# A change to a kernel

A Trainium2 kernel in Tile. Each change is traced through the code before it is run; then its result is given, and at the end why.

## The kernel

This version passes the check below.

~~~python
from contextlib import ExitStack
import concourse.bass as bass
import concourse.tile as tile
from concourse import mybir
from concourse.masks import make_identity
from concourse._compat import with_exitstack
F32 = mybir.dt.float32
I32 = mybir.dt.int32
AF = mybir.ActivationFunctionType
ALU = mybir.AluOpType
AX = mybir.AxisListType
P = 128
GROUPS = 32
EPS = 1e-5
HEADS0, D0 = 4, 64
HEADS1, D1 = 8, 32
TB = 512
DEN_MAX = 1e25
RDEN_MAX = 1e20
class Later:
    def __init__(self):
        self.queue = []
    def after(self, steps, fn):
        self.queue.append([steps, fn])
    def tick(self):
        due = []
        for q in self.queue:
            q[0] -= 1
        due = [q for q in self.queue if q[0] <= 0]
        self.queue = [q for q in self.queue if q[0] > 0]
        for _, fn in due:
            fn()
    def flush(self):
        while self.queue:
            self.tick()
@with_exitstack
def kernel_body(
    ctx: ExitStack,
    tc: tile.TileContext,
    x: bass.AP,
    w_proj: bass.AP,
    b_proj: bass.AP,
    w_out: bass.AP,
    b_out: bass.AP,
    gn1_w: bass.AP,
    gn1_b: bass.AP,
    gn2_w: bass.AP,
    gn2_b: bass.AP,
    qkv_wT: bass.AP,
    proj_wT: bass.AP,
    proj_b: bass.AP,
    phys_bias: bass.AP,
    mlp_w1T: bass.AP,
    mlp_b1: bass.AP,
    mlp_w2T: bass.AP,
    mlp_b2: bass.AP,
    out: bass.AP,
):
    nc = tc.nc
    B, C, S = x.shape
    HID = mlp_w1T.shape[1]
    CC = C // P
    SB = S // P
    NT = S // TB
    HC = HID // P
    GSZ = C // GROUPS
    const = ctx.enter_context(tc.tile_pool(name="const", bufs=1))
    wp = const.tile([P, CC, 3, HEADS0, D0], F32, name="wp")
    for t in (1, 0, 2):
        for cc in range(CC):
            nc.scalar.dma_start(
                wp[:, cc, t],
                w_proj[cc * P : (cc + 1) * P, :].rearrange(
                    "p (h t d) -> p t h d", t=3, d=D0
                )[:, t],
            )
    bp = b_proj.rearrange("(g i t d) -> i t d g", i=2, t=3, d=D0)
    bqk = const.tile([P, 2, HEADS0 // 2], F32, name="bqk")
    for i in range(2):
        for t in range(2):
            nc.gpsimd.dma_start(bqk[i * D0 : (i + 1) * D0, t, :], bp[i, t])
    bv = const.tile([P, HEADS0, D0], F32, name="bv")
    nc.gpsimd.dma_start(
        bv,
        b_proj.rearrange("(h t d) -> t h d", t=3, d=D0)[2].partition_broadcast(P),
    )
    pb = const.tile([P, HEADS1], F32, name="pb")
    nc.gpsimd.dma_start(pb, phys_bias.partition_broadcast(P))
    def load_vec(v, n, name):
        t = const.tile([P, n], F32, name=name)
        nc.gpsimd.dma_start(t, v.rearrange("(c p) -> p c", p=P))
        return t
    bo = load_vec(b_out, CC, "bo")
    g1w = load_vec(gn1_w, CC, "g1w")
    g1b = load_vec(gn1_b, CC, "g1b")
    g2w = load_vec(gn2_w, CC, "g2w")
    g2b = load_vec(gn2_b, CC, "g2b")
    pjb = load_vec(proj_b, CC, "pjb")
    m1b = load_vec(mlp_b1, HC, "m1b")
    m2b = load_vec(mlp_b2, CC, "m2b")
    def load_mat(w, name):
        k, n = w.shape
        t = const.tile([P, k // P, n], F32, name=name)
        nc.scalar.dma_start(t, w.rearrange("(c p) n -> p c n", p=P))
        return t
    wo = load_mat(w_out, "wo")
    wq = load_mat(qkv_wT, "wq")
    wpj = load_mat(proj_wT, "wpj")
    w1 = load_mat(mlp_w1T, "w1")
    w2 = load_mat(mlp_w2T, "w2")
    ident = const.tile([P, P], F32, name="ident")
    make_identity(nc, ident)
    gind = const.tile([P, P // GSZ], F32, name="gind")
    nc.vector.tensor_reduce(
        gind, ident.rearrange("p (g j) -> p g j", j=GSZ), AX.X, ALU.add
    )
    gavg = const.tile([P, P // GSZ, GSZ], F32, name="gavg")
    nc.vector.tensor_scalar(
        gavg,
        gind.unsqueeze(2).to_broadcast([P, P // GSZ, GSZ]),
        1.0 / GSZ,
        None,
        ALU.mult,
    )
    gavg = gavg.rearrange("p g j -> p (g j)")
    mhalf = const.tile([P, CC], F32, name="mhalf")
    nc.gpsimd.memset(mhalf, -0.5)
    ones = const.tile([P, D0], F32, name="ones")
    nc.gpsimd.memset(ones, 1.0)
    ebias = const.tile([P, HEADS1], F32, name="ebias")
    nc.scalar.activation(ebias, pb, AF.Exp)
    eones = const.tile([P, HEADS1, D1], F32, name="eones")
    nc.vector.tensor_copy(eones, ebias.unsqueeze(2).to_broadcast([P, HEADS1, D1]))
    in_range = const.tile([P, 1], I32, name="in_range")
    with ExitStack() as first:
        first_pass(
            first, tc, x, out,
            dict(
                wp=wp, bqk=bqk, bv=bv, pb=pb, bo=bo, g1w=g1w, g1b=g1b, g2w=g2w,
                g2b=g2b, pjb=pjb, m1b=m1b, m2b=m2b, wo=wo, wq=wq, wpj=wpj, w1=w1,
                w2=w2, ident=ident, gavg=gavg, mhalf=mhalf, ones=ones, eones=eones,
                in_range=in_range,
            ),
        )
    good = nc.values_load(in_range[0:1, 0:1], min_val=0, max_val=1)
    with tc.If(good == 0):
        with ExitStack() as again:
            general_pass(
                again, tc, x, out,
                dict(
                    wp=wp, bqk=bqk, bv=bv, pb=pb, bo=bo, g1w=g1w, g1b=g1b, g2w=g2w,
                    g2b=g2b, pjb=pjb, m1b=m1b, m2b=m2b, wo=wo, wq=wq, wpj=wpj, w1=w1,
                    w2=w2, ident=ident, gavg=gavg, mhalf=mhalf,
                ),
            )
def first_pass(ctx, tc, x, out, k):
    nc = tc.nc
    B, C, S = x.shape
    CC, SB, NT = C // P, S // P, S // TB
    HC = k["w1"].shape[2] // P
    later = Later()
    act = ctx.enter_context(tc.tile_pool(name="act", bufs=1))
    work = ctx.enter_context(tc.tile_pool(name="work", bufs=2))
    small = ctx.enter_context(tc.tile_pool(name="small", bufs=4))
    ps_s = ctx.enter_context(
        tc.tile_pool(name="ps_s", bufs=3, space=bass.MemoryType.PSUM)
    )
    ps_a = ctx.enter_context(
        tc.tile_pool(name="ps_a", bufs=2, space=bass.MemoryType.PSUM)
    )
    def wide(name):
        return ps_s.tile([P, 2, TB], F32, tag="s", name=name)
    def bank(name):
        return ps_a.tile([P, TB], F32, tag="acc", name=name)
    blocks = 2 * B * NT * CC
    dsum = act.tile([P, blocks], F32, name="dsum")
    rsum = act.tile([P, blocks], F32, name="rsum")
    block = iter(range(blocks))
    def load_x(b):
        t = act.tile([P, CC, S], F32, tag="x", name=f"x_{b}", bufs=3)
        for cc in range(CC):
            nc.sync.dma_start(t[:, cc, :], x[b, cc * P : (cc + 1) * P, :])
        return t
    def attention(layer, b, D, qT, kT, v_of, ones_of, scale, project):
        key = f"{layer}_{b}"
        G = P // D
        pairs = G // 2
        kbs = 2 // pairs
        items = [(t, c) for t in range(NT) for c in range(CC)]
        steps = SB // kbs
        res = act.tile([P, CC, S], F32, tag="res", name=f"res_{key}")
        accs, held, sums = {}, {}, {}
        pending = None
        def scores(i, j):
            t, c = items[i]
            es = []
            for kb in range(j * kbs, (j + 1) * kbs):
                s = [wide(f"s_{key}_{i}_{kb}_{n}") for n in range(pairs)]
                for g in range(G):
                    nc.tensor.matmul(
                        s[g // 2][:, g % 2, :],
                        kT[g * D : (g + 1) * D, c, kb * P : (kb + 1) * P],
                        qT[g * D : (g + 1) * D, c, t * TB : (t + 1) * TB],
                        start=True,
                        stop=True,
                    )
                for n in range(pairs):
                    e = work.tile(
                        [P, 2, TB], F32, tag="e", name=f"e_{key}_{i}_{kb}_{n}", bufs=7
                    )
                    nc.scalar.activation(e, s[n], AF.Exp, scale=scale)
                    es.append((kb, n, e))
            return i, j, es
        def weigh(i, j, es):
            t, c = items[i]
            if j == 0:
                accs[i] = bank(f"acc_{key}_{i}")
            for kb, n, e in es:
                for m in range(2):
                    g = 2 * n + m
                    nc.tensor.matmul(
                        accs[i][g * D : (g + 1) * D, :],
                        v_of(c * G + g, kb),
                        e[:, m, :],
                        start=(kb == 0),
                        stop=(kb == SB - 1),
                    )
            for kb, n, e in es:
                if kb == 0:
                    held[i, n] = e
                    continue
                if kb == 1:
                    sums[i, n] = work.tile(
                        [P, 2, TB], F32, tag="es", name=f"es_{key}_{i}_{n}", bufs=4
                    )
                nc.vector.tensor_add(
                    sums[i, n], held.pop((i, n)) if kb == 1 else sums[i, n], e
                )
            if j == steps - 1:
                r = res[:, c, t * TB : (t + 1) * TB]
                nc.scalar.copy(r, accs.pop(i))
                later.after(1, lambda: normalise(i, r))
        def normalise(i, r):
            t, c = items[i]
            den = bank(f"den_{key}_{i}")
            for g in range(G):
                nc.tensor.matmul(
                    den[g * D : (g + 1) * D, :],
                    ones_of(c * G + g),
                    sums[i, g // 2][:, g % 2, :],
                    start=True,
                    stop=True,
                )
            rden = work.tile([P, TB], F32, tag="rden", name=f"rden_{key}_{i}", bufs=2)
            at = next(block)
            nc.vector.reciprocal(rden, den)
            for src, dst in ((den, dsum), (rden, rsum)):
                copy = work.tile([P, TB], F32, tag="copy", name=f"copy_{key}_{i}", bufs=1)
                nc.scalar.activation(
                    copy, src, AF.Identity, accum_out=dst[:, at : at + 1]
                )
            nc.vector.tensor_mul(r, r, rden)
            if c == CC - 1:
                later.after(2, lambda: project(t, res))
        for i in range(len(items)):
            for j in range(steps):
                now = scores(i, j)
                if pending:
                    weigh(*pending)
                pending = now
                yield
        weigh(*pending)
        yield
    def out_proj(key, w, nk, src, bias, xs, t, stats):
        ps = wide(f"{key}_{t}")
        for co in range(CC):
            for kc in range(nk):
                nc.tensor.matmul(
                    ps[:, co, :],
                    w[:, kc, co * P : (co + 1) * P],
                    src(kc),
                    start=(kc == 0),
                    stop=(kc == nk - 1),
                )
        for co in range(CC):
            y = xs[:, co, t * TB : (t + 1) * TB]
            nc.vector.scalar_tensor_tensor(
                y, ps[:, co, :], bias[:, co : co + 1], y, ALU.add, ALU.add
            )
            if stats is not None:
                nc.vector.bn_stats(stats[:, co, t, :], y)
    def group_norm(key, src, stats, gw, gb, y):
        st = {}
        def means():
            mv = small.tile([P, CC, 2], F32, tag="mv", name=f"mv_{key}")
            for cc in range(CC):
                nc.vector.bn_aggr(mv[:, cc, :], stats[:, cc].rearrange("p t k -> p (t k)"))
            mean_c = small.tile([P, CC], F32, tag="mean_c", name=f"mean_c_{key}")
            nc.vector.tensor_copy(mean_c, mv[:, :, 0])
            st.update(mv=mv, mean_c=mean_c)
            later.after(1, variances)
        def variances():
            ps = bank(f"gm_{key}")
            nc.tensor.matmul(ps[:, :CC], k["gavg"], st["mean_c"], start=True, stop=True)
            mean = small.tile([P, CC], F32, tag="mean", name=f"mean_{key}")
            nc.vector.tensor_copy(mean, ps[:, :CC])
            dv = small.tile([P, CC], F32, tag="dv", name=f"dv_{key}")
            nc.vector.tensor_sub(dv, st["mean_c"], mean)
            sq = small.tile([P, CC], F32, tag="sq", name=f"sq_{key}")
            nc.vector.tensor_mul(sq, dv, dv)
            tv = small.tile([P, CC], F32, tag="tv", name=f"tv_{key}")
            nc.vector.tensor_add(tv, sq, st["mv"][:, :, 1])
            st.update(mean=mean, tv=tv)
            later.after(1, apply)
        def apply():
            ps = bank(f"gv_{key}")
            nc.tensor.matmul(ps[:, :CC], k["gavg"], st["tv"], start=True, stop=True)
            ve = small.tile([P, CC], F32, tag="ve", name=f"ve_{key}")
            nc.vector.tensor_scalar(ve, ps[:, :CC], EPS, None, ALU.add)
            rstd = small.tile([P, CC], F32, tag="rstd", name=f"rstd_{key}")
            nc.gpsimd.tensor_tensor(rstd, ve, k["mhalf"], ALU.pow)
            a = small.tile([P, CC], F32, tag="ga", name=f"ga_{key}")
            nc.vector.tensor_mul(a, rstd, gw)
            ma = small.tile([P, CC], F32, tag="gma", name=f"gma_{key}")
            nc.vector.tensor_mul(ma, st["mean"], a)
            c = small.tile([P, CC], F32, tag="gc", name=f"gc_{key}")
            nc.vector.tensor_sub(c, gb, ma)
            for t in range(NT):
                sl = slice(t * TB, (t + 1) * TB)
                for cc in range(CC):
                    nc.vector.tensor_scalar(
                        y[:, cc, sl], src[:, cc, sl],
                        a[:, cc : cc + 1], c[:, cc : cc + 1], ALU.mult, ALU.add,
                    )
        means()
    def qkv(key, D, src, weights, b_qk, b_v, v_op, qT, kT, v_dst):
        def qk(ch, which, dst):
            ps = wide(f"qk_{key}_{ch}_{which}")
            for t in range(NT):
                for cc in range(CC):
                    nc.tensor.matmul(
                        ps[:, t, :],
                        weights(cc, which)[:, ch * P : (ch + 1) * P],
                        src[:, cc, t * TB : (t + 1) * TB],
                        start=(cc == 0),
                        stop=(cc == CC - 1),
                    )
            d = dst[:, ch, :].rearrange("p (t s) -> p t s", t=NT)
            if b_qk is None:
                nc.scalar.copy(d, ps)
            else:
                nc.scalar.activation(
                    d, ps, AF.Identity, bias=b_qk[:, which, ch : ch + 1]
                )
        def v(half):
            ps = wide(f"v_{key}_{half}")
            n = SB // 2
            for i in range(n):
                sb = half * n + i
                o = ps[:, i // 2, (i % 2) * C : (i % 2 + 1) * C]
                for cc in range(CC):
                    nc.tensor.matmul(
                        o,
                        src[:, cc, sb * P : (sb + 1) * P],
                        weights(cc, 2),
                        start=(cc == 0),
                        stop=(cc == CC - 1),
                    )
            H = C // D
            nc.vector.tensor_tensor(
                v_dst[:, half * n : (half + 1) * n],
                ps.rearrange("p a (b h d) -> p (a b) h d", b=2, d=D),
                b_v.unsqueeze(1).to_broadcast([P, n, H, D]),
                v_op,
            )
        qk(0, 1, kT)
        yield
        qk(0, 0, qT)
        yield
        v(0)
        yield
        v(1)
        yield
        for ch in range(1, CC):
            qk(ch, 1, kT)
            yield
            qk(ch, 0, qT)
            yield
    def qkv_0(b, xb):
        q = act.tile([P, CC, S], F32, tag="q0", name=f"q0_{b}")
        kk = act.tile([P, CC, S], F32, tag="k0", name=f"k0_{b}")
        v = act.tile([P, SB, HEADS0, D0], F32, tag="v0", name=f"v0_{b}")
        return (q, kk, v), qkv(
            f"a{b}", D0, xb,
            lambda cc, which: k["wp"][:, cc, which].rearrange("p h d -> p (h d)"),
            k["bqk"], k["bv"], ALU.add, q, kk, v,
        )
    def qkv_1(b, xn):
        q = act.tile([P, CC, S], F32, tag="q1", name=f"q1_{b}")
        kk = act.tile([P, CC, S], F32, tag="k1", name=f"k1_{b}")
        v = act.tile([P, SB, HEADS1, D1], F32, tag="v1", name=f"v1_{b}")
        return (q, kk, v), qkv(
            f"b{b}", D1, xn,
            lambda cc, which: k["wq"][:, cc, which * C : (which + 1) * C],
            None, k["eones"], ALU.mult, q, kk, v,
        )
    def attention_0(b, qkv_tiles, xb, norm):
        q, kk, v = qkv_tiles
        stats = small.tile([P, CC, NT, 6], F32, tag="st0", name=f"st0_{b}", bufs=2)
        def project(t, res):
            out_proj(
                f"o{b}", k["wo"], CC,
                lambda kc: res[:, kc, t * TB : (t + 1) * TB],
                k["bo"], xb, t, stats,
            )
            if t == NT - 1:
                norm(stats)
        return attention(
            "a", b, D0, q, kk, lambda h, kb: v[:, kb, h], lambda h: k["ones"],
            float(D0) ** -0.5, project,
        )
    def attention_1(b, qkv_tiles, xb, norm):
        q, kk, v = qkv_tiles
        stats = small.tile([P, CC, NT, 6], F32, tag="st1", name=f"st1_{b}", bufs=2)
        def project(t, res):
            out_proj(
                f"j{b}", k["wpj"], CC,
                lambda kc: res[:, kc, t * TB : (t + 1) * TB],
                k["pjb"], xb, t, stats,
            )
            if t == NT - 1:
                norm(stats)
        return attention(
            "b", b, D1, q, kk, lambda h, kb: v[:, kb, h], lambda h: k["eones"][:, h],
            float(D1) ** -0.5, project,
        )
    def mlp(b, xb, hn):
        gs = {}
        def hidden(t):
            for hp in range(HC // 2):
                ps = wide(f"m1_{b}_{t}_{hp}")
                for n in range(2):
                    hc = 2 * hp + n
                    for cc in range(CC):
                        nc.tensor.matmul(
                            ps[:, n, :],
                            k["w1"][:, cc, hc * P : (hc + 1) * P],
                            hn[:, cc, t * TB : (t + 1) * TB],
                            start=(cc == 0),
                            stop=(cc == CC - 1),
                        )
                    g = work.tile([P, TB], F32, tag="g", name=f"g_{b}_{t}_{hc}", bufs=9)
                    nc.scalar.activation(
                        g, ps[:, n, :], AF.Gelu, bias=k["m1b"][:, hc : hc + 1]
                    )
                    gs[t, hc] = g
        def reduce(t, co, half):
            n = TB // 2
            ps = wide(f"m2_{b}_{t}_{co}_{half}")[:, 0, :n]
            for hc in range(HC):
                nc.tensor.matmul(
                    ps,
                    k["w2"][:, hc, co * P : (co + 1) * P],
                    gs[t, hc][:, half * n : (half + 1) * n],
                    start=(hc == 0),
                    stop=(hc == HC - 1),
                )
            y = xb[:, co, t * TB + half * n : t * TB + (half + 1) * n]
            nc.vector.scalar_tensor_tensor(
                y, ps, k["m2b"][:, co : co + 1], y, ALU.add, ALU.add
            )
            if half:
                nc.sync.dma_start(
                    out[b, co * P : (co + 1) * P, t * TB : (t + 1) * TB],
                    xb[:, co, t * TB : (t + 1) * TB],
                )
        pieces = []
        for t in range(NT):
            pieces.append(lambda t=t: hidden(t))
            for co in range(CC):
                for half in range(2):
                    pieces.append(lambda t=t, co=co, half=half: reduce(t, co, half))
        return pieces
    def run(stage, fill=None):
        for n, _ in enumerate(stage):
            later.tick()
            for piece in (fill or {}).get(n, ()):
                piece()
    def normed(name):
        return act.tile([P, CC, S], F32, tag="gn", name=name, bufs=2)
    FILL = (1, 2, 6, 9, 12, 15, 16, 20, 23, 27)
    xs = {0: load_x(0)}
    tiles0, stage = qkv_0(0, xs[0])
    run(stage)
    pieces = []
    for b in range(B):
        if b + 1 < B:
            xs[b + 1] = load_x(b + 1)
        xn = normed(f"xn_{b}")
        run(
            attention_0(
                b, tiles0, xs[b],
                lambda st, b=b, xn=xn: group_norm(
                    f"g{b}", xs[b], st, k["g1w"], k["g1b"], xn
                ),
            )
        )
        if b + 1 < B:
            tiles0, stage = qkv_0(b + 1, xs[b + 1])
            run(stage)
        else:
            for piece in pieces[:5]:
                piece()
                later.tick()
            pieces = pieces[5:]
        later.flush()
        tiles1, stage = qkv_1(b, xn)
        run(stage)
        hn = normed(f"hn_{b}")
        run(
            attention_1(
                b, tiles1, xs[b],
                lambda st, b=b, hn=hn: group_norm(
                    f"h{b}", xs[b], st, k["g2w"], k["g2b"], hn
                ),
            ),
            {at: [piece] for at, piece in zip(FILL, pieces)},
        )
        pieces = mlp(b, xs[b], hn)
    later.flush()
    for piece in pieces:
        piece()
    ok = small.tile([P, 2], F32, name="ok", bufs=1)
    for j, (what, most) in enumerate(((dsum, DEN_MAX), (rsum, RDEN_MAX))):
        top = small.tile([P, 1], F32, tag="top", name=f"top_{j}")
        nc.vector.tensor_reduce(top, what, AX.X, ALU.add)
        nc.vector.tensor_scalar(ok[:, j : j + 1], top, most, None, ALU.is_le)
    both = small.tile([P, 1], F32, name="both", bufs=1)
    nc.vector.tensor_mul(both, ok[:, 0:1], ok[:, 1:2])
    row = bank("ok_row")
    nc.tensor.transpose(row[0:1, :P], both, k["ident"])
    least = small.tile([P, 1], F32, name="least", bufs=1)
    nc.vector.tensor_reduce(least[0:1], row[0:1, :P], AX.X, ALU.min)
    nc.vector.tensor_copy(k["in_range"][0:1], least[0:1])
def general_pass(ctx, tc, x, out, k):
    nc = tc.nc
    B, C, S = x.shape
    CC, SB, NT, QT = C // P, S // P, S // TB, TB // P
    HC = k["w1"].shape[2] // P
    act = ctx.enter_context(tc.tile_pool(name="g_act", bufs=1))
    work = ctx.enter_context(tc.tile_pool(name="g_work", bufs=2))
    small = ctx.enter_context(tc.tile_pool(name="g_small", bufs=2))
    ps_s = ctx.enter_context(
        tc.tile_pool(name="g_ps_s", bufs=2, space=bass.MemoryType.PSUM)
    )
    ps_m = ctx.enter_context(
        tc.tile_pool(name="g_ps_m", bufs=4, space=bass.MemoryType.PSUM)
    )
    pbs = small.tile([P, HEADS1], F32, name="pbs", bufs=1)
    nc.vector.tensor_scalar(pbs, k["pb"], float(D1) ** 0.5, None, ALU.mult)
    def mm_tile(name):
        return ps_m.tile([P, TB], F32, tag="mm", name=name)
    def attention(key, H, D, qA, kA, vA, scale, bias, resT):
        nb = H // qA.shape[1]
        per = P // D
        for t in range(NT):
            tb = slice(t * TB, (t + 1) * TB)
            for h in range(H):
                lo, sl = (h % nb) * 64, h // nb
                nm = small.tile([P, QT], F32, tag="nm", name=f"nm_{key}_{t}_{h}")
                for j in range(QT):
                    qb = t * QT + j
                    s = ps_s.tile([P, NT, TB], F32, tag="s", name=f"m_{key}_{t}_{h}_{j}")
                    for u in range(NT):
                        nc.tensor.matmul(
                            s[:, u, :],
                            qA[lo : lo + D, sl, qb * P : (qb + 1) * P],
                            kA[lo : lo + D, sl, u * TB : (u + 1) * TB],
                            start=True,
                            stop=True,
                        )
                    nc.vector.tensor_reduce(
                        nm[:, j : j + 1], s, AX.XY, ALU.max, negate=True
                    )
                row = mm_tile(f"row_{key}_{t}_{h}")
                for j in range(QT):
                    nc.tensor.transpose(
                        row[0:1, j * P : (j + 1) * P], nm[:, j : j + 1], k["ident"]
                    )
                d = qA[lo + D : lo + D + 1, sl, tb]
                if bias is None:
                    nc.vector.tensor_copy(d, row[0:1, :])
                else:
                    nc.vector.tensor_scalar(
                        d, row[0:1, :], pbs[0:1, h : h + 1], None, ALU.subtract
                    )
                acc = mm_tile(f"acc_{key}_{t}_{h}")
                for kb in range(SB):
                    s = ps_s.tile([P, NT, TB], F32, tag="s", name=f"w_{key}_{t}_{h}_{kb}")
                    nc.tensor.matmul(
                        s[:, 0, :],
                        kA[lo : lo + D + 1, sl, kb * P : (kb + 1) * P],
                        qA[lo : lo + D + 1, sl, tb],
                        start=True,
                        stop=True,
                    )
                    e = work.tile([P, TB], F32, tag="e", name=f"e_{key}_{t}_{h}_{kb}")
                    nc.scalar.activation(
                        e, s[:, 0, :], AF.Exp, scale=scale,
                        bias=0.0 if bias is None else bias[:, h : h + 1],
                    )
                    nc.tensor.matmul(
                        acc[: 2 * D, :],
                        vA[:, kb, h].rearrange("p o d -> p (o d)"),
                        e,
                        start=(kb == 0),
                        stop=(kb == SB - 1),
                    )
                rden = work.tile([P, TB], F32, tag="rden", name=f"rden_{key}_{t}_{h}")
                nc.vector.reciprocal(rden[:D, :], acc[D : 2 * D, :])
                r0 = (h % per) * D
                nc.vector.tensor_mul(
                    resT[r0 : r0 + D, h // per, tb], acc[:D, :], rden[:D, :]
                )
    def out_proj(key, w, nk, src, bias, xs, t, stats):
        for co in range(CC):
            ps = mm_tile(f"{key}_{t}_{co}")
            for kc in range(nk):
                nc.tensor.matmul(
                    ps,
                    w[:, kc, co * P : (co + 1) * P],
                    src(kc),
                    start=(kc == 0),
                    stop=(kc == nk - 1),
                )
            y = xs[:, co, t * TB : (t + 1) * TB]
            nc.vector.scalar_tensor_tensor(
                y, ps, bias[:, co : co + 1], y, ALU.add, ALU.add
            )
            if stats is not None:
                nc.vector.bn_stats(stats[:, co, t, :], y)
    def group_norm(key, src, stats, gw, gb):
        def tiny(name):
            return small.tile([P, CC], F32, tag=name, name=f"{name}_{key}")
        mv = small.tile([P, CC, 2], F32, tag="mv", name=f"mv_{key}")
        for cc in range(CC):
            nc.vector.bn_aggr(mv[:, cc, :], stats[:, cc].rearrange("p t k -> p (t k)"))
        mean_c, mean, dv, sq, tv = (tiny(n) for n in ("mean_c", "mean", "dv", "sq", "tv"))
        ve, rstd, a, ma, c = (tiny(n) for n in ("ve", "rstd", "a", "ma", "c"))
        nc.vector.tensor_copy(mean_c, mv[:, :, 0])
        ps = mm_tile(f"gm_{key}")
        nc.tensor.matmul(ps[:, :CC], k["gavg"], mean_c, start=True, stop=True)
        nc.vector.tensor_copy(mean, ps[:, :CC])
        nc.vector.tensor_sub(dv, mean_c, mean)
        nc.vector.tensor_mul(sq, dv, dv)
        nc.vector.tensor_add(tv, sq, mv[:, :, 1])
        ps2 = mm_tile(f"gv_{key}")
        nc.tensor.matmul(ps2[:, :CC], k["gavg"], tv, start=True, stop=True)
        nc.vector.tensor_scalar(ve, ps2[:, :CC], EPS, None, ALU.add)
        nc.gpsimd.tensor_tensor(rstd, ve, k["mhalf"], ALU.pow)
        nc.vector.tensor_mul(a, rstd, gw)
        nc.vector.tensor_mul(ma, mean, a)
        nc.vector.tensor_sub(c, gb, ma)
        y = act.tile([P, CC, S], F32, tag="gn", name=f"gn_{key}")
        for cc in range(CC):
            nc.vector.tensor_scalar(
                y[:, cc, :], src[:, cc, :],
                a[:, cc : cc + 1], c[:, cc : cc + 1], ALU.mult, ALU.add,
            )
        return y
    def qkv(key, H, D, src, weights, b_qk, b_v):
        nb, per = (1, 2) if D == 64 else (2, 4)
        qA = act.tile([P, H // nb, S], F32, tag="qA", name=f"qA_{key}")
        kA = act.tile([P, H // nb, S], F32, tag="kA", name=f"kA_{key}")
        vA = act.tile([P, SB, H, 2, D], F32, tag="vA", name=f"vA_{key}")
        for i in range(nb):
            nc.gpsimd.memset(kA[i * 64 + D : i * 64 + D + 1], 1.0)
        nc.gpsimd.memset(vA[:, :, :, 1, :], 1.0)
        for ch in range(CC):
            for which, dst in ((0, qA), (1, kA)):
                for t in range(NT):
                    ps = mm_tile(f"qk_{key}_{ch}_{which}_{t}")
                    for cc in range(CC):
                        nc.tensor.matmul(
                            ps,
                            weights(cc, which)[:, ch * P : (ch + 1) * P],
                            src[:, cc, t * TB : (t + 1) * TB],
                            start=(cc == 0),
                            stop=(cc == CC - 1),
                        )
                    for i in range(per):
                        h = ch * per + i
                        lo = (h % nb) * 64
                        d = dst[lo : lo + D, h // nb, t * TB : (t + 1) * TB]
                        p = ps[i * D : (i + 1) * D, :]
                        if b_qk is None:
                            nc.vector.tensor_copy(d, p)
                        else:
                            bias = b_qk[i * D : (i + 1) * D, which, ch : ch + 1]
                            nc.vector.tensor_scalar(d, p, bias, None, ALU.add)
        for sb in range(SB):
            ps = mm_tile(f"v_{key}_{sb}")
            for cc in range(CC):
                nc.tensor.matmul(
                    ps[:, :C],
                    src[:, cc, sb * P : (sb + 1) * P],
                    weights(cc, 2),
                    start=(cc == 0),
                    stop=(cc == CC - 1),
                )
            psv = ps[:, :C].rearrange("p (h d) -> p h d", d=D)
            if b_v is None:
                nc.vector.tensor_copy(vA[:, sb, :, 0, :], psv)
            else:
                nc.vector.tensor_tensor(vA[:, sb, :, 0, :], psv, b_v, ALU.add)
        return qA, kA, vA
    with tc.For_i(0, B, 1) as b:
        xb = act.tile([P, CC, S], F32, tag="x", name="gx")
        nc.sync.dma_start(
            xb, x[bass.ds(b, 1)].rearrange("o (c p) s -> p (o c) s", p=P)
        )
        res = act.tile([P, CC, S], F32, tag="res", name="gres")
        st = small.tile([P, CC, NT, 6], F32, tag="st", name="gst0")
        attention(
            "ga", HEADS0, D0,
            *qkv(
                "ga", HEADS0, D0, xb,
                lambda cc, which: k["wp"][:, cc, which].rearrange("p h d -> p (h d)"),
                k["bqk"], k["bv"],
            ),
            float(D0) ** -0.5, None, res,
        )
        for t in range(NT):
            out_proj(
                "go", k["wo"], CC, lambda kc: res[:, kc, t * TB : (t + 1) * TB],
                k["bo"], xb, t, st,
            )
        xn = group_norm("gg", xb, st, k["g1w"], k["g1b"])
        res1 = act.tile([P, CC, S], F32, tag="res", name="gres1")
        st1 = small.tile([P, CC, NT, 6], F32, tag="st", name="gst1")
        attention(
            "gb", HEADS1, D1,
            *qkv(
                "gb", HEADS1, D1, xn,
                lambda cc, which: k["wq"][:, cc, which * C : (which + 1) * C],
                None, None,
            ),
            float(D1) ** -0.5, k["pb"], res1,
        )
        for t in range(NT):
            out_proj(
                "gj", k["wpj"], CC, lambda kc: res1[:, kc, t * TB : (t + 1) * TB],
                k["pjb"], xb, t, st1,
            )
        hn = group_norm("gh", xb, st1, k["g2w"], k["g2b"])
        for t in range(NT):
            g = act.tile([P, HC, TB], F32, tag="g", name=f"gg_{t}")
            for hc in range(HC):
                ps = mm_tile(f"gm1_{t}_{hc}")
                for cc in range(CC):
                    nc.tensor.matmul(
                        ps,
                        k["w1"][:, cc, hc * P : (hc + 1) * P],
                        hn[:, cc, t * TB : (t + 1) * TB],
                        start=(cc == 0),
                        stop=(cc == CC - 1),
                    )
                nc.scalar.activation(
                    g[:, hc, :], ps, AF.Gelu, bias=k["m1b"][:, hc : hc + 1]
                )
            out_proj("gm2", k["w2"], HC, lambda kc: g[:, kc, :], k["m2b"], xb, t, None)
        nc.sync.dma_start(
            out[bass.ds(b, 1)].rearrange("o (c p) s -> p (o c) s", p=P), xb
        )
def kernel(**inputs):
    import numpy as _np
    import concourse.bacc as _bacc
    import concourse.tile as _tile
    from concourse import mybir as _mybir
    from concourse.bass_utils import run_bass_kernel_spmd as _run
    x = _np.asarray(inputs["x"])
    B, C, H, W = x.shape
    given = {"x": x.reshape(B, C, H * W)}
    for name in (
        "L0_conv_w_proj", "L0_conv_b_proj", "L0_conv_w_out", "L0_conv_b_out",
        "L1_conv_gn1_w", "L1_conv_gn1_b", "L1_conv_gn2_w", "L1_conv_gn2_b",
        "L1_conv_qkv_w", "L1_conv_proj_w", "L1_conv_proj_b", "L1_conv_phys_bias",
        "L1_conv_mlp_w1", "L1_conv_mlp_b1", "L1_conv_mlp_w2", "L1_conv_mlp_b2",
    ):
        a = _np.asarray(inputs[name])
        if name in ("L1_conv_qkv_w", "L1_conv_proj_w", "L1_conv_mlp_w1", "L1_conv_mlp_w2"):
            a = a.T
        elif name == "L1_conv_phys_bias":
            a = a.reshape(-1)
        given[name] = a
    nc = _bacc.Bacc("TRN2", target_bir_lowering=False, num_devices=1)
    arrays, args = {}, []
    for name, a in given.items():
        a = _np.ascontiguousarray(a)
        arrays[f"in_{name}_dram"] = a
        args.append(nc.dram_tensor(f"in_{name}_dram", a.shape, _mybir.dt.from_np(a.dtype), kind="ExternalInput").ap())
    args.append(nc.dram_tensor("out_0_dram", (B, C, H * W), F32, kind="ExternalOutput").ap())
    with _tile.TileContext(nc) as tc:
        kernel_body(tc, *args)
    r = _run(nc, [arrays], core_ids=[0])
    return r.results[0]["out_0_dram"].reshape(B, C, H, W)
~~~

## The check

Each version is built for the chip and then run in the instruction-level simulator with its race detector on. The run must end, and the outputs must be finite and agree with the reference within bounds. A version can fail by a data race, a semaphore race, a deadlock, NaN or inf, wrong values, a read of memory that it has not written, or a refusal by the build. The simulator fills memory that was never written with NaN and refuses most reads of bytes that still belong to an earlier tile. Tile gives a tile its slot at its first write; tiles of one tag take their slots in the order in which the code first writes them, while other ready work may be reordered; a deadlock over slots is found when the kernel is built.

## Change 1, to the kernel above

~~~diff
--- before.py
+++ after.py
@@ -184,62 +184,90 @@
     def attention(layer, b, D, qT, kT, v_of, ones_of, scale, project):
         key = f"{layer}_{b}"
         G = P // D
-        pairs = G // 2
-        kbs = 2 // pairs
+        H2 = TB // 2
         items = [(t, c) for t in range(NT) for c in range(CC)]
-        steps = SB // kbs
+        steps = []
+        if G == 2:
+            blocks_ = [(i, kb, None) for i in range(len(items)) for kb in range(SB)]
+            steps = [blocks_[n : n + 3] for n in range(0, len(blocks_), 3)]
+        else:
+            for i in range(0, len(items), 2):
+                two = [(i + n, kb) for n in range(2) for kb in range(SB)]
+                for n in range(0, len(two), 3):
+                    if n + 3 > len(two):
+                        steps.append([(*u, None) for u in two[n:]])
+                        continue
+                    steps.append([(*two[n], None), (*two[n + 1], 0)])
+                    steps.append([(*two[n + 1], 1), (*two[n + 2], None)])
         res = act.tile([P, CC, S], F32, tag="res", name=f"res_{key}")
         accs, held, sums = {}, {}, {}
-        pending = None
-        def scores(i, j):
+        def scores(i, kb, part):
             t, c = items[i]
-            es = []
-            for kb in range(j * kbs, (j + 1) * kbs):
-                s = [wide(f"s_{key}_{i}_{kb}_{n}") for n in range(pairs)]
-                for g in range(G):
+            name = f"{key}_{i}_{kb}_{part}"
+            nq = TB if part is None else H2
+            q0 = t * TB + (part or 0) * H2
+            per = 2 * TB // nq
+            out = []
+            tiles = [
+                wide(f"s_{name}_{n}").rearrange("p a b -> p (a b)").rearrange(
+                    "p (g q) -> p g q", q=nq
+                )
+                for n in range(G // per)
+            ]
+            for g in range(G):
+                nc.tensor.matmul(
+                    tiles[g // per][:, g % per, :],
+                    kT[g * D : (g + 1) * D, c, kb * P : (kb + 1) * P],
+                    qT[g * D : (g + 1) * D, c, q0 : q0 + nq],
+                    start=True,
+                    stop=True,
+                )
+            for n, s in enumerate(tiles):
+                e = work.tile([P, 2, TB], F32, tag="e", name=f"e_{name}_{n}", bufs=8)
+                e = e.rearrange("p a b -> p (a b)").rearrange("p (g q) -> p g q", q=nq)
+                nc.scalar.activation(e, s, AF.Exp, scale=scale)
+                out.append((n * per, e))
+            return (i, kb, part), out
+        def weigh(at, es):
+            i, kb, part = at
+            t, c = items[i]
+            sl = slice(0, TB) if part is None else slice(part * H2, (part + 1) * H2)
+            if kb == 0:
+                accs[i] = bank(f"acc_{key}_{i}")
+            for g0, e in es:
+                for m in range(e.shape[1]):
+                    g = g0 + m
                     nc.tensor.matmul(
-                        s[g // 2][:, g % 2, :],
-                        kT[g * D : (g + 1) * D, c, kb * P : (kb + 1) * P],
-                        qT[g * D : (g + 1) * D, c, t * TB : (t + 1) * TB],
-                        start=True,
-                        stop=True,
-                    )
-                for n in range(pairs):
-                    e = work.tile(
-                        [P, 2, TB], F32, tag="e", name=f"e_{key}_{i}_{kb}_{n}", bufs=7
-                    )
-                    nc.scalar.activation(e, s[n], AF.Exp, scale=scale)
-                    es.append((kb, n, e))
-            return i, j, es
-        def weigh(i, j, es):
-            t, c = items[i]
-            if j == 0:
-                accs[i] = bank(f"acc_{key}_{i}")
-            for kb, n, e in es:
-                for m in range(2):
-                    g = 2 * n + m
-                    nc.tensor.matmul(
-                        accs[i][g * D : (g + 1) * D, :],
+                        accs[i][g * D : (g + 1) * D, sl],
                         v_of(c * G + g, kb),
                         e[:, m, :],
                         start=(kb == 0),
                         stop=(kb == SB - 1),
                     )
-            for kb, n, e in es:
-                if kb == 0:
-                    held[i, n] = e
-                    continue
-                if kb == 1:
-                    sums[i, n] = work.tile(
-                        [P, 2, TB], F32, tag="es", name=f"es_{key}_{i}_{n}", bufs=4
-                    )
-                nc.vector.tensor_add(
-                    sums[i, n], held.pop((i, n)) if kb == 1 else sums[i, n], e
-                )
-            if j == steps - 1:
+            if kb == 0:
+                held[i] = es
+            else:
+                if i not in sums:
+                    sums[i] = work.tile(
+                        [P, 4, TB], F32, tag="es", name=f"es_{key}_{i}", bufs=2
+                    )
+                for g0, e in es:
+                    n = e.shape[1]
+                    if kb > 1:
+                        d = sums[i][:, g0 : g0 + n, sl]
+                        nc.vector.tensor_add(d, d, e)
+                    else:
+                        for h0, h in held[i]:
+                            if g0 <= h0 < g0 + n:
+                                nc.vector.tensor_add(
+                                    sums[i][:, h0 : h0 + 2, sl],
+                                    h[:, :, sl],
+                                    e[:, h0 - g0 : h0 - g0 + 2, :],
+                                )
+            if kb == SB - 1 and part != 0:
                 r = res[:, c, t * TB : (t + 1) * TB]
                 nc.scalar.copy(r, accs.pop(i))
-                later.after(1, lambda: normalise(i, r))
+                later.after(2, lambda: normalise(i, r))
         def normalise(i, r):
             t, c = items[i]
             den = bank(f"den_{key}_{i}")
@@ -247,29 +275,32 @@
                 nc.tensor.matmul(
                     den[g * D : (g + 1) * D, :],
                     ones_of(c * G + g),
-                    sums[i, g // 2][:, g % 2, :],
+                    sums[i][:, g, :],
                     start=True,
                     stop=True,
                 )
             rden = work.tile([P, TB], F32, tag="rden", name=f"rden_{key}_{i}", bufs=2)
+            nc.vector.reciprocal(rden, den)
+            nc.vector.tensor_mul(r, r, rden)
+            later.after(2, lambda: guard(i, den, rden))
+            if c == CC - 1:
+                later.after(2, lambda: project(t, res))
+        def guard(i, den, rden):
             at = next(block)
-            nc.vector.reciprocal(rden, den)
             for src, dst in ((den, dsum), (rden, rsum)):
                 copy = work.tile([P, TB], F32, tag="copy", name=f"copy_{key}_{i}", bufs=1)
                 nc.scalar.activation(
                     copy, src, AF.Identity, accum_out=dst[:, at : at + 1]
                 )
-            nc.vector.tensor_mul(r, r, rden)
-            if c == CC - 1:
-                later.after(2, lambda: project(t, res))
-        for i in range(len(items)):
-            for j in range(steps):
-                now = scores(i, j)
-                if pending:
-                    weigh(*pending)
-                pending = now
-                yield
-        weigh(*pending)
+        pending = []
+        for step in steps:
+            now = [scores(*u) for u in step]
+            for p in pending:
+                weigh(*p)
+            pending = now
+            yield
+        for p in pending:
+            weigh(*p)
         yield
     def out_proj(key, w, nk, src, bias, xs, t, stats):
         ps = wide(f"{key}_{t}")
@@ -373,19 +404,13 @@
                 b_v.unsqueeze(1).to_broadcast([P, n, H, D]),
                 v_op,
             )
-        qk(0, 1, kT)
-        yield
-        qk(0, 0, qT)
-        yield
-        v(0)
-        yield
-        v(1)
-        yield
+        pieces = [
+            lambda: qk(0, 1, kT), lambda: qk(0, 0, qT), lambda: v(0), lambda: v(1)
+        ]
         for ch in range(1, CC):
-            qk(ch, 1, kT)
-            yield
-            qk(ch, 0, qT)
-            yield
+            pieces.append(lambda ch=ch: qk(ch, 1, kT))
+            pieces.append(lambda ch=ch: qk(ch, 0, qT))
+        return pieces
     def qkv_0(b, xb):
         q = act.tile([P, CC, S], F32, tag="q0", name=f"q0_{b}")
         kk = act.tile([P, CC, S], F32, tag="k0", name=f"k0_{b}")
@@ -436,24 +461,23 @@
         )
     def mlp(b, xb, hn):
         gs = {}
-        def hidden(t):
-            for hp in range(HC // 2):
-                ps = wide(f"m1_{b}_{t}_{hp}")
-                for n in range(2):
-                    hc = 2 * hp + n
-                    for cc in range(CC):
-                        nc.tensor.matmul(
-                            ps[:, n, :],
-                            k["w1"][:, cc, hc * P : (hc + 1) * P],
-                            hn[:, cc, t * TB : (t + 1) * TB],
-                            start=(cc == 0),
-                            stop=(cc == CC - 1),
-                        )
-                    g = work.tile([P, TB], F32, tag="g", name=f"g_{b}_{t}_{hc}", bufs=9)
-                    nc.scalar.activation(
-                        g, ps[:, n, :], AF.Gelu, bias=k["m1b"][:, hc : hc + 1]
-                    )
-                    gs[t, hc] = g
+        def hidden(t, hp):
+            ps = wide(f"m1_{b}_{t}_{hp}")
+            for n in range(2):
+                hc = 2 * hp + n
+                for cc in range(CC):
+                    nc.tensor.matmul(
+                        ps[:, n, :],
+                        k["w1"][:, cc, hc * P : (hc + 1) * P],
+                        hn[:, cc, t * TB : (t + 1) * TB],
+                        start=(cc == 0),
+                        stop=(cc == CC - 1),
+                    )
+                g = work.tile([P, TB], F32, tag="g", name=f"g_{b}_{t}_{hc}", bufs=9)
+                nc.scalar.activation(
+                    g, ps[:, n, :], AF.Gelu, bias=k["m1b"][:, hc : hc + 1]
+                )
+                gs[t, hc] = g
         def reduce(t, co, half):
             n = TB // 2
             ps = wide(f"m2_{b}_{t}_{co}_{half}")[:, 0, :n]
@@ -476,7 +500,8 @@
                 )
         pieces = []
         for t in range(NT):
-            pieces.append(lambda t=t: hidden(t))
+            for hp in range(HC // 2):
+                pieces.append(lambda t=t, hp=hp: hidden(t, hp))
             for co in range(CC):
                 for half in range(2):
                     pieces.append(lambda t=t, co=co, half=half: reduce(t, co, half))
@@ -484,15 +509,18 @@
     def run(stage, fill=None):
         for n, _ in enumerate(stage):
             later.tick()
-            for piece in (fill or {}).get(n, ()):
-                piece()
+            if fill and n in fill:
+                fill[n]()
+    def run_pieces(pieces):
+        for piece in pieces:
+            piece()
+            later.tick()
     def normed(name):
         return act.tile([P, CC, S], F32, tag="gn", name=name, bufs=2)
-    FILL = (1, 2, 6, 9, 12, 15, 16, 20, 23, 27)
     xs = {0: load_x(0)}
-    tiles0, stage = qkv_0(0, xs[0])
-    run(stage)
-    pieces = []
+    tiles0, first_qkv = qkv_0(0, xs[0])
+    run_pieces(first_qkv)
+    ml = []
     for b in range(B):
         if b + 1 < B:
             xs[b + 1] = load_x(b + 1)
@@ -505,17 +533,15 @@
                 ),
             )
         )
+        first_qkv = []
         if b + 1 < B:
-            tiles0, stage = qkv_0(b + 1, xs[b + 1])
-            run(stage)
-        else:
-            for piece in pieces[:5]:
-                piece()
-                later.tick()
-            pieces = pieces[5:]
+            tiles0, first_qkv = qkv_0(b + 1, xs[b + 1])
+        gap = first_qkv if b == 0 else ml[:8]
+        run_pieces(gap)
         later.flush()
-        tiles1, stage = qkv_1(b, xn)
-        run(stage)
+        fill = ml[12:] + (first_qkv if b > 0 else [])
+        tiles1, second_qkv = qkv_1(b, xn)
+        run_pieces(second_qkv[:4] + ml[8:12] + second_qkv[4:])
         hn = normed(f"hn_{b}")
         run(
             attention_1(
@@ -524,12 +550,11 @@
                     f"h{b}", xs[b], st, k["g2w"], k["g2b"], hn
                 ),
             ),
-            {at: [piece] for at, piece in zip(FILL, pieces)},
-        )
-        pieces = mlp(b, xs[b], hn)
+            {2 * n + 1: piece for n, piece in enumerate(fill)},
+        )
+        ml = mlp(b, xs[b], hn)
     later.flush()
-    for piece in pieces:
-        piece()
+    run_pieces(ml)
     ok = small.tile([P, 2], F32, name="ok", bufs=1)
     for j, (what, most) in enumerate(((dsum, DEN_MAX), (rsum, RDEN_MAX))):
         top = small.tile([P, 1], F32, tag="top", name=f"top_{j}")
~~~

### Trace

1. The diff, in order.
- `attention` planning: `steps` becomes a list of units `(i, kb, part)`, three wide tiles a step.
- `scores`: tag `s` (two banks a tile) is viewed as `[P, g, nq]`, nq 512 or 256; tag `e` goes from 7 to 8 bufs.
- `weigh`: column slices of `acc`; `es` becomes `[P,4,TB]` with 2 bufs.
- `normalise`/`guard`: the two accumulating activations move two ticks later, so `den` and `rden` live longer.
- `qkv`: the generator becomes a piece list; `mlp.hidden`: one piece per `hp` in place of one per t.
- Driver: pieces are dealt to the gap, to `second_qkv`, and to odd positions of attention 1.

2. Shapes. Heads 4×64 give C=256, CC=2. `qk` puts NT blocks in a `[P,2,TB]` tile, so NT=2, S=1024, SB=8. The constants (`bufs=9` for `g`, the slices 8/12) fit HC=8, which the printed lines do not state: 4 hidden and 4 reduce pieces per t, 16 in all.

3. Do the unit lists split a unit that must stay whole? For D=64, 32 units give 11 steps, none split. For D=32 a pair has 16 units; n=0,3,6,9,12 give two steps each and n=15 gives one, so 11 a pair and 22 in all. Split indices are 1,4,7,10,13, that is kb 1,4,7 of the first item and kb 2,5 of the second. Indices 0 and 8 (kb 0) are whole, so `accs[i] = bank(...)` runs once an item and `start=(kb == 0)` covers all 512 columns of each 32-partition quadrant. Later half-column matmuls add where bits are set. At kb 7 the copy waits for `part != 0`, so part 1 has been added. Sound as far as the bits go.

4. Are the sums right? Item 0, kb 1, part 0: e is `[P,4,256]`, `held[0]` has entries at 0 and 2 shaped `[P,2,512]`. Both satisfy `g0 <= h0 < g0 + n`, giving `sums[:, h0:h0+2, 0:256]`; part 1 fills 256:512. Item 1's kb 1 is index 9, whole, and each e matches one h. kb 2 on writes `sums[:, g0:g0+n, sl]` in shapes that match. For D=64 only rows 0:2 are written, and `sums[i][:, g, :]` reads g<2. Every byte read was written.

5. Do the `acc` slots (2) lock up? Take attention 0 after an attention 1. The old item 3's `normalise` fires at tick 0, `guard` and `project` at tick 2, `gm` at tick 3. `acc_1` is written in iteration 3, after `acc_0`'s last matmul and copy. Tick 4 writes `den_0` (slot freed by `gm`), then `gv`. At that point `acc_1` and `den_0` hold both slots, and `guard(0)` is traced only at tick 6. Can `gv` wait for ever? `guard(0)` needs only `den_0`, `rden_0` and the `copy` slot, whose earlier user ended at tick 2. The intervening exps need score matmuls, which use tag `s`. None needs `gv`, so other ready work reaches the guard and frees the slot; `acc_2` comes after `gv` in tag order and blocks neither. No cycle.

6. `res` has one buffer. The old `project` is traced at tick 2; the new `res` is first written by the copy at unit 7, iteration 3. The last reader precedes the first writer in the trace.

7. Fill positions: at most 4 + 6 = 10 pieces, positions 1 to 19; attention 1 yields 23 times, so none is lost. `hidden(1, ·)` follows the t=0 reduces, so 8 `g` tiles of 9 live. `hn` is applied at tick 4, before `ml[:8]`. All guards run: 4 items × 2 layers × B equals `blocks`, and the last flush precedes the `dsum` read.

8. Space, bytes per partition with 32-byte padding and HC=8. const 36,576. act 98,304 plus 64·B for the two sum tiles. work: e 32,768, es 16,384, g 18,432, rden 4,096, copy 2,048, total 73,728. small about 2,016. The sum is 210,624 + 64·B, within about 212,800 for B up to 34. B is not printed; at the small batches this code suggests, it fits.

9. The split score tiles in PSUM. With part 0 and D=32: `nq = 256`, `per = 4`, one tile, viewed as `[P,4,256]`. Column g starts at byte 1024·g. So g=0 and g=1 lie in the tile's first 2 KiB bank, g=2 and g=3 in its second. Does the shared bank hurt accumulation? Each matmul is alone with `start=True, stop=True` on disjoint columns; clearing bits leaves data, so values stand.

10. Does it hurt concurrency? The operands are `kT[g * D : (g + 1) * D, ...]` and `qT[g * D : (g + 1) * D, ...]`: g=0 starts at partition 0, g=1 at 32. These are different row tiles, K=32, M=128, both outputs covering all four quadrants. The Trainium skill's TensorE page says matmuls in distinct row groups run concurrently, starting about 4 ns apart. Its PSUM page says different row tiles may not access one bank at the same time, that software must keep them apart, and that such writes to one bank × quadrant raise a collision, at 4 or more columns with error 1004. Here each writes 256 columns.

11. Does anything separate g=0 from g=1? They are consecutive instructions in `for g in range(G)`, on one engine, with disjoint columns and no reader between. Queue order starts and ends them in order but does not stop them overlapping; Tile adds only queue order between two TensorE writes, and that is not enough across row tiles. In the removed code `s[g // 2][:, g % 2, :]` spanned 512 columns, so each g had its own bank. The whole units still do; the split units do not.

12. It recurs in every split: 10 half units a pair, two banks each, first in attention 1 of batch 0, at index 1 part 0. Full-K matmuls (`acc`, `den`, `qk`, `v`) use one row tile and are untouched.

13. Weighing: the arithmetic, slots, order and space close. The standing fault is two row tiles writing one PSUM bank with nothing between them, certain in the code's order. The forecast is a PSUM bank conflict reported as a data race; the remaining doubt is whether the detector models concurrency of row tiles.

Verdict before the run: it fails with a data race (chance of passing: 27 in 100).

### Result

The version failed with a data race.

~~~text
PsumBankConflict: PSUM bank conflict (core 0): PE WRITE(s_b_0_0_1_0_0_651) and the earlier PE WRITE(s_b_0_0_1_0_0_651) both use PSUM bank 2, partitions 0-31, and nothing orders them: the earlier instruction is PE instruction #247 and engine PE is only synchronized with PE instructions through #242. PSUM collision: two Tensor Engine matmuls from different row tiles (stationary operands at SBUF partitions 0 and 32, tiling mode 32x128) write the same PSUM bank quadrant (partitions 0-127 and 0-127) without ordering. The PE array runs different row tiles of one tiling mode concurrently; on trn2 this is NRT error 1004 (PSUM_COLLISION) at 4 or more fp32 columns per matmul and silently wrong sums at 1-2 columns.
Prior Instruction I-652 :  PE Matmult wait:S[Activation_49]>=57 out=[dt.float32@s_b_0_0_1_0_0_651_set:[[1024, 128], [1, 256]]] in=[dt.float32@q1_0_591_set:[[2048, 32], [1, 256]], dt.float32@k1_0_592_set+128:[[2048, 32], [1, 128]]] start_tensor_calc=True stop_tensor_calc=True tile_size=(32, 128) tile_position=(0, 0) 
Current Instruction I-653 :  PE Matmult out=[dt.float32@s_b_0_0_1_0_0_651_set+256:[[1024, 128], [1, 256]]] in=[dt.float32@q1_0_591_set+65536:[[2048, 32], [1, 256]], dt.float32@k1_0_592_set+65664:[[2048, 32], [1, 128]]] start_tensor_calc=True stop_tensor_calc=True tile_size=(32, 128) tile_position=(32, 0) 
~~~

## Trying a fix

Steps 10 and 11 found it: I-652 and I-653 are g=0 and g=1 of unit (0, 1, part 0), 256 columns each in PSUM bank 2, stationary operands at partitions 0 and 32, unordered. Splitting a unit by head pair keeps one bank per row tile.

~~~diff
--- before.py
+++ after.py
@@ -185,5 +185,4 @@
         key = f"{layer}_{b}"
         G = P // D
-        H2 = TB // 2
         items = [(t, c) for t in range(NT) for c in range(CC)]
         steps = []
@@ -205,15 +204,16 @@
             t, c = items[i]
             name = f"{key}_{i}_{kb}_{part}"
-            nq = TB if part is None else H2
-            q0 = t * TB + (part or 0) * H2
-            per = 2 * TB // nq
+            nq = TB
+            q0 = t * TB
+            per = 2
+            pairs = range(G // per) if part is None else [part]
             out = []
-            tiles = [
-                wide(f"s_{name}_{n}").rearrange("p a b -> p (a b)").rearrange(
+            tiles = {
+                n: wide(f"s_{name}_{n}").rearrange("p a b -> p (a b)").rearrange(
                     "p (g q) -> p g q", q=nq
                 )
-                for n in range(G // per)
-            ]
-            for g in range(G):
+                for n in pairs
+            }
+            for g in range(pairs[0] * per, (pairs[-1] + 1) * per):
                 nc.tensor.matmul(
                     tiles[g // per][:, g % per, :],
@@ -223,5 +223,5 @@
                     stop=True,
                 )
-            for n, s in enumerate(tiles):
+            for n, s in tiles.items():
                 e = work.tile([P, 2, TB], F32, tag="e", name=f"e_{name}_{n}", bufs=8)
                 e = e.rearrange("p a b -> p (a b)").rearrange("p (g q) -> p g q", q=nq)
@@ -232,5 +232,5 @@
             i, kb, part = at
             t, c = items[i]
-            sl = slice(0, TB) if part is None else slice(part * H2, (part + 1) * H2)
+            sl = slice(0, TB)
             if kb == 0:
                 accs[i] = bank(f"acc_{key}_{i}")
~~~

Every score matmul now fills one 512-column bank alone, and a half unit still takes one wide tile, so three tiles a step remain. Part 0 weighs and sums heads 0 and 1, part 1 heads 2 and 3; kb 0 stays whole, and the copy waits for part 1. The peak of tag e stays 3 + 3 + 2 = 8. No tile grows. The remaining risk is a fault later in the run that the first one hid. Chance of passing: 90 in 100.

The patched version passed the check.

The pass bears out the cause, and the patch cures it: each score matmul has a bank to itself, with no order added. It keeps the half units but gives up halving by columns, so four heads no longer run in one half unit. `nq`, `per` and `sl` are now constants that could be dropped. `tag e` still peaks at 8 of its 8 buffers. The run was in the simulator, not on a chip.

## Why change 1 failed

The rule is in the Trainium skill's PSUM page: different row tiles may not write one bank and quadrant at the same time, disjoint columns or not. Before the change, `s[g // 2][:, g % 2, :]` spanned 512 columns, 2,048 bytes, so each head had its own bank.

A chip would be harmed: the page gives error 1004 for such writes at 4 or more columns, and these write 256.

The trace in hindsight. The verdict before the run was right. Step 10 decided it, on the byte layout of step 9, and step 11 ruled out any ordering. The pair named is the one step 12 predicted: index 1, part 0 of attention 1, batch 0.

The recounts hold: 11 and 22 steps, 10 half units a pair, fill positions 1 to 19 against 23 yields, and 210,624 + 64·B bytes. Steps 2, 7 and 8 rest on HC=8, and step 8 on a small B; neither is printed.

The result settles step 13's doubt whether the detector models row tiles. Because the version built, it also closes the slot deadlock of step 5 and the space sum of step 8. The column-half sums of step 4 were not run to the end; the patched version splits the sums by head pair, and those passed.

To carry over. When a change narrows or repacks the outputs of matmuls whose operands start at different row tiles, recompute each output's byte offset and partitions: two such outputs that share a 2 KiB PSUM bank and a 32-partition quadrant can collide even on disjoint columns unless something orders them, and TensorE queue order does not separate row tiles.
